# A change to a kernel

A Trainium2 kernel in Tile. Each change is traced through the code before it is run; then its result is given, and at the end why.

## The inputs

The reference program's inputs, by name, type and shape:

~~~text
x: float32 [32, 64, 128]
ctx_1024: float32 [32, 1601, 128]
mask_BxS2_ik0: int32 [32, 1601]
mask_1x1xSxS2_bk1: bool [1, 1, 64, 1601]
mask_BxSxS2_bk1: bool [32, 64, 1601]
L0_xattn_Wq: float32 [128, 128]
L0_xattn_bq: float32 [128]
L0_xattn_Wk: float32 [128, 128]
L0_xattn_bk: float32 [128]
L0_xattn_Wv: float32 [128, 128]
L0_xattn_bv: float32 [128]
L0_attn_W_to: float32 [64, 128]
L0_attn_log_decay: float32 [32]
L0_attn_frequencies: float32 [32]
L0_attn_W_from: float32 [128, 64]
L0_attn_ln1_g: float32 [128]
L0_attn_ln1_b: float32 [128]
L0_attn_ln3_g: float32 [128]
L0_attn_ln3_b: float32 [128]
L0_attn_W_ffn1: float32 [512, 128]
L0_attn_b_ffn1: float32 [512]
L0_attn_W_ffn2: float32 [128, 512]
L0_attn_b_ffn2: float32 [128]
L0_ffn_Wg: float32 [128, 16]
L0_ffn_w1: float32 [16, 128, 512]
L0_ffn_w2: float32 [16, 512, 128]
L1_xattn_Wq: float32 [128, 128]
L1_attn_W_attn: float32 [128, 256]
L1_attn_b_attn: float32 [256]
L1_attn_W_k2: float32 [128, 128]
L1_attn_b_k2: float32 [128]
L1_attn_W_proj: float32 [128, 128]
L1_attn_b_proj: float32 [128]
L1_ffn_uzman_embeddings: float32 [8, 128]
L1_ffn_W1: float32 [8, 128, 512]
L1_ffn_b1: float32 [8, 512]
L1_ffn_W2: float32 [8, 512, 128]
L1_ffn_b2: float32 [8, 128]
L1_ffn_onbellek_durumu: float32 [8]
L2_xattn_W_q: float32 [128, 128]
L2_xattn_W_k: float32 [128, 128]
L2_xattn_W_v: float32 [128, 128]
L2_xattn_W_o: float32 [128, 128]
L2_attn_W_in: float32 [512, 128]
L2_attn_conv_w: float32 [256, 1, 4]
L2_attn_conv_b: float32 [256]
L2_attn_W_x: float32 [96, 256]
L2_attn_W_dt: float32 [256, 64]
L2_attn_b_dt: float32 [256]
L2_attn_log_A: float32 [256, 16]
L2_attn_D_param: float32 [256]
L2_attn_W_out: float32 [128, 256]
L2_attn_ln_w: float32 [128]
L2_attn_ln_b: float32 [128]
L2_ffn_W_base: float32 [128, 128]
L2_ffn_b_base: float32 [128]
L2_ffn_Wd1: float32 [8, 128, 32]
L2_ffn_bd1: float32 [8, 32]
L2_ffn_Wd2: float32 [8, 32, 128]
L2_ffn_bd2: float32 [8, 128]
L2_ffn_Wa_down: float32 [8, 128, 64]
L2_ffn_ba_down: float32 [8, 64]
L2_ffn_Wa_up: float32 [8, 64, 128]
L2_ffn_ba_up: float32 [8, 128]
L3_xattn_Wq: float32 [128, 128]
L3_xattn_bq: float32 [128]
L3_xattn_Wk: float32 [128, 128]
L3_xattn_bk: float32 [128]
L3_xattn_Wv: float32 [128, 128]
L3_xattn_bv: float32 [128]
L3_attn_w_qkv: float32 [384, 128]
L3_attn_w_out: float32 [128, 128]
L3_ffn_w_gate: float32 [352, 128]
L3_ffn_w_up: float32 [352, 128]
L3_ffn_w_down: float32 [128, 352]
~~~

## The kernel

This version passes the check below. Parts that the changes do not touch are left out, as marked.

~~~python
import heapq
import math
from contextlib import ExitStack
import concourse.bass as bass
import concourse.tile as tile
from concourse import mybir
from concourse.masks import make_identity
F32 = mybir.dt.float32
F16 = mybir.dt.float16
BF16 = mybir.dt.bfloat16
I32 = mybir.dt.int32
U8 = mybir.dt.uint8
AF = mybir.ActivationFunctionType
ALU = mybir.AluOpType
AX = mybir.AxisListType
B, S, D, S2 = 32, 64, 128, 1601
NG = 4
GT = 4
KB0 = 1201
KC, NKC = 100, 4
KW = KC * NKC
NEG = -1.0e9
EPS = 1e-5
CH, NCHUNK = 128, 23
SLOT = {"L0_attn": "wbig", "L2_ffn": "wbig", "L0_xattn": "wx1", "L3_xattn": "wx1", "gates": "wgt", "L3_attn": "wgt"}
SIZES = [(64, 32), (512, 11), (1024, 6), (2048, 14), (4112, 11)]
SKEW = (4, 100, 14, 60)
def _blobs(i):
    import numpy as np
    T = lambda a: np.swapaxes(a, -1, -2)
    col = lambda v: v.reshape(-1, 128).T
    row = lambda v: np.broadcast_to(v.reshape(1, -1), (128, v.size))
    def pad(a):
        o = np.zeros((128,) + a.shape[1:], a.dtype)
        o[:a.shape[0]] = a
        return o
    chunk = lambda a: a.reshape(-1, 128, a.shape[-1]).swapaxes(0, 1)
    L = {}
    for x in ("L0_xattn", "L3_xattn"):
        L[x] = dict(WqT=T(i[x + "_Wq"]), WkT=T(i[x + "_Wk"]), Wv=i[x + "_Wv"], bq=col(i[x + "_bq"]), bk=col(i[x + "_bk"]), bv=row(i[x + "_bv"]))
    x = "L0_attn_"
    q4 = lambda a: np.tile(a, (4,) + (1,) * (a.ndim - 1))
    L["L0_attn"] = dict(w1=T(i[x + "W_ffn1"]), w2=chunk(T(i[x + "W_ffn2"])), g1=col(i[x + "ln1_g"]), b1=col(i[x + "ln1_b"]), g3=col(i[x + "ln3_g"]),
                        b3=col(i[x + "ln3_b"]), bf1=col(i[x + "b_ffn1"]), bf2=row(i[x + "b_ffn2"]), wf=np.tile(T(i[x + "W_from"]), (2, 1)),
                        wto=q4(i[x + "W_to"].reshape(2, 32, 128).swapaxes(0, 1)), ld=q4(i[x + "log_decay"].reshape(32, 1)), fr=q4(i[x + "frequencies"].reshape(32, 1)))
    x = "L1_ffn_"
    L["gates"] = dict(wg=i["L0_ffn_Wg"], wq1=i["L1_xattn_Wq"], wq1T=T(i["L1_xattn_Wq"]), emb=pad(i[x + "uzman_embeddings"]), on=row(i[x + "onbellek_durumu"]), b2=pad(i[x + "b2"]))
    x = "L1_attn_"
    L["L1_attn"] = dict(wa=i[x + "W_attn"], wk2=i[x + "W_k2"], wp=i[x + "W_proj"], ba=col(i[x + "b_attn"]), bk2=col(i[x + "b_k2"]), bp=row(i[x + "b_proj"]))
    x = "L2_xattn_"
    L["L2_xattn"] = {c: T(i[x + "W_" + c]) for c in "qkvo"}
    x = "L2_attn_"
    L["L2_attn"] = dict(win=T(i[x + "W_in"]), wx=chunk(T(i[x + "W_x"])), wdt=pad(T(i[x + "W_dt"])), wout=chunk(T(i[x + "W_out"])),
                        cw=chunk(i[x + "conv_w"].reshape(256, 4)), cb=col(i[x + "conv_b"]), bdt=col(i[x + "b_dt"]), dp=col(i[x + "D_param"]),
                        lw=col(i[x + "ln_w"]), lb=col(i[x + "ln_b"]), la=chunk(i[x + "log_A"]))
    x = "L2_ffn_"
    wd2 = np.zeros((2, 128, 4, 128), np.float32)
    for e in range(8):
        wd2[e // 4, 32 * (e % 4):32 * (e % 4) + 32, e % 4] = i[x + "Wd2"][e]
    L["L2_ffn"] = dict(wb=i[x + "W_base"], bb=row(i[x + "b_base"]), wd1=i[x + "Wd1"].swapaxes(0, 1), wd2=wd2.swapaxes(0, 1), bd1=col(i[x + "bd1"]),
                       wad=i[x + "Wa_down"].swapaxes(0, 1), bad=col(i[x + "ba_down"]), wau=chunk(i[x + "Wa_up"].reshape(512, 128)), bau=pad(i[x + "ba_up"]))
    L["L3_attn"] = dict(wqkv=T(i["L3_attn_w_qkv"]), wout=T(i["L3_attn_w_out"]))
    f = (1.0 / 10000.0 ** (np.arange(4, dtype=np.float32) / np.float32(4))).astype(np.float32)
    ang = (np.arange(S, dtype=np.float32)[None, :] * f[np.arange(D) % 4][:, None]).astype(np.float32)
    rot = np.zeros((D, D), np.float32)
    for c in range(D):
        rot[c + 4 if c % 8 < 4 else c - 4, c] = -1.0 if c % 8 < 4 else 1.0
    L["L3_attn"].update(rope=np.stack([np.cos(ang), np.sin(ang)], 1).astype(np.float32), rot=rot)
    x = "L3_ffn_"
    p352 = lambda a: np.concatenate([a, np.zeros((32, 128), a.dtype)]).reshape(3, 128, 128).swapaxes(0, 1)
    L["L3_ffn"] = dict(wg=p352(i[x + "w_gate"]), wu=p352(i[x + "w_up"]), wd=i[x + "w_down"])
    out = {}
    for k, d in L.items():
        at, n, parts = {}, 0, []
        for m, a in d.items():
            a = np.asarray(a).reshape(128, -1)
            at[m] = (n, a.shape[1])
            n += a.shape[1]
            parts.append(a)
        out[k] = (np.ascontiguousarray(np.concatenate(parts, 1)), at)
    return out
def layout(i):
# ... lines 83 to 88 left out
    E = 16
    o["moe0"] = np.concatenate([i["L0_ffn_w1"], i["L0_ffn_w2"].reshape(E, 4, 128, 128).swapaxes(1, 2).reshape(E, 128, 512)], 2)
    E = 8
    o["moe1"] = np.concatenate([i["L1_ffn_W1"], i["L1_ffn_W2"].reshape(E, 4, 128, 128).swapaxes(1, 2).reshape(E, 128, 512),
                                i["L1_ffn_b1"].reshape(E, 4, 128).swapaxes(1, 2)], 2).reshape(E * 128, 1028)
    o["bd2"] = i["L2_ffn_bd2"].reshape(1, 1024)
    return {k: np.ascontiguousarray(v) for k, v in o.items()}, {k: at for k, (_, at) in blobs.items()}
class Net:
    sizes = SIZES
    def __init__(self, ctx, tc, A, at, out):
        self.tc, self.nc, self.A, self.at, self.out = tc, tc.nc, A, at, out
        self.c = ctx.enter_context(tc.tile_pool(name="const", bufs=1))
        self.w = ctx.enter_context(tc.tile_pool(name="work", bufs=2))
        self.pp = ctx.enter_context(tc.tile_pool(name="psum", bufs=2, space=bass.MemoryType.PSUM))
        self.dr = ctx.enter_context(tc.tile_pool(name="dram", bufs=1, space=bass.MemoryType.DRAM))
        self._n = 0
        self._blob = {}
        self.free = {}
        self.done = set()
    def nm(self, s):
        self._n += 1
        return f"{s}_{self._n}"
    def ps(self, shape=(128, 512), dt=F32):
        return self.pp.tile(list(shape), dt, tag="ps", name=self.nm("ps"), bufs=6)
    def pl(self):
        return self.pp.tile([128, 512], F32, tag="pl", name=self.nm("pl"), bufs=2)
    def t(self, name, shape, dt=F32):
        n = 1
        for s in shape[1:]:
            n *= s
        n *= {F32: 4, I32: 4, F16: 2, BF16: 2, U8: 1}[dt]
        for size, bufs in self.sizes:
            if n <= size:
                el = {F32: 4, I32: 4, F16: 2, BF16: 2, U8: 1}[dt]
                return self.w.tile(list(shape), dt, tag=f"c{size}", name=self.nm(name), bufs=bufs)
        raise ValueError(name)
    def ct(self, tag, shape, dt=F32, slot=None, bufs=None):
        return self.c.tile(list(shape), dt, tag=slot or tag, name=self.nm(tag), **({"bufs": bufs} if bufs else {}))
    def mm(self, out, lhsT, rhs, start=True, stop=True, **kw):
        return self.nc.tensor.matmul(out, lhsT, rhs, start=start, stop=stop, **kw)
    def take(self, kind):
        while not self.free[kind]:
            yield 1
        return self.free[kind].pop(0)
    def give(self, kind, a):
        self.free[kind].append(a)
    def after(self, *marks):
        while not self.done.issuperset(marks):
            yield 1
    def mark(self, m):
        self.done.add(m)
        yield 0
    def blob(self, L):
        if L not in self._blob:
            a = self.A["w_" + L]
            tl = self.ct("w_" + L, list(a.shape), slot=SLOT.get(L))
            self.nc.sync.dma_start(tl, a)
            self._blob[L] = {k: tl[:, s:s + n] for k, (s, n) in self.at[L].items()}
        return self._blob[L]
    def init(self):
        nc = self.nc
        self.ident = self.ct("ident", [128, 128])
# ... lines 151 to 161 left out
    def store(self, g):
        self.nc.sync.dma_start(self.out[g * 512:(g + 1) * 512, :].rearrange("(j p) d -> p j d", p=128), self.x[g])
# ... lines 164 to 176 left out
    def center(self, x, mv, r, name="y"):
        nc = self.nc
        nb = self.t("lnnb", [128, GT])
        nc.vector.scalar_tensor_tensor(nb, mv[:, :, 0], -1.0, r, ALU.mult, ALU.mult)
        y = self.t(name, [128, GT, D])
        for j in range(GT):
            nc.scalar.activation(y[:, j, :], x[:, j, :], AF.Identity, bias=nb[:, j:j + 1], scale=r[:, j:j + 1])
        yield 1
        return y
    def ln(self, x, name="y"):
        mv, r = yield from self.stats(x)
        return (yield from self.center(x, mv, r, name=name))
    def ln2(self, x):
        nc = self.nc
        mv, r = yield from self.stats(x)
        y = yield from self.center(x, mv, r)
        q = self.t("lnq", [128, 3, GT])
        nc.vector.tensor_tensor(q[:, 0], r, r, ALU.mult)
        nc.vector.tensor_tensor(q[:, 0], q[:, 0], mv[:, :, 1], ALU.mult)
        nc.vector.tensor_scalar_add(q[:, 0], q[:, 0], EPS)
        nc.gpsimd.tensor_tensor(q[:, 1], q[:, 0], self.mhalf[:, 0:1].to_broadcast([128, GT]), ALU.pow)
        yield 1.3
        nc.vector.tensor_tensor(q[:, 2], q[:, 1], r, ALU.mult)
        return y, (yield from self.center(x, mv, q[:, 2], name="y2"))
    def tr(self, y, n=GT):
        p = self.ps()
        for j in range(n):
            self.nc.tensor.transpose(p[:, j * 128:(j + 1) * 128], y[:, j, :], self.ident)
        return p
    def yT(self, y, g=None, b=None, name="yT"):
        p = self.tr(y)
        o = self.t(name, [128, 512])
        if g is None:
            self.nc.scalar.copy(o, p)
        else:
            self.nc.scalar.activation(o, p, AF.Identity, bias=b, scale=g)
        yield 1.6
        return o
    def r3(self, a):
        return a.rearrange("p (j d) -> p j d", j=GT)
# ... lines 217 to 229 left out
    def mask0_pre(self):
        nc = self.nc
        mi = self.t("mi", [B, KW], I32)
        nc.sync.dma_start(mi, self.A["mask0"][:, KB0:KB0 + KW])
        self.mneg = self.ct("mneg", [B, KW], BF16)
        nc.vector.tensor_scalar(self.mneg, mi, 0, NEG, ALU.is_equal, ALU.mult)
        self.identb = self.ct("identb", [B, B], BF16)
        nc.vector.tensor_copy(self.identb, self.ident[0:B, 0:B])
    def mask3_pre(self):
        nc = self.nc
        self.negid = self.ct("negid", [128, 128], BF16)
        nc.vector.tensor_scalar(self.negid, self.ident, NEG, None, ALU.mult)
    def xattn1(self, L, g):
        nc, A = self.nc, self.A
# ... lines 244 to 255 left out
        nc.scalar.activation(zT, pz, AF.Identity, bias=m1[:, 128:129])
# ... lines 257 to 263 left out
        UN = self.t("UN", [128, GT, D])
        for j in range(GT):
# ... lines 266 to 284 left out
            P = self.t("P", [128, KW])
# ... lines 286 to 292 left out
            PT = self.t("PT", [KC, 512])
# ... lines 294 to 302 left out
        UT = yield from self.yT(UN)
# ... lines 304 to 308 left out
    def l0_attn_pre(self):
# ... lines 310 to 333 left out
        R = self.l0R = self.ct("l0R", [128, 128])
# ... lines 335 to 344 left out
    def l0_attn_a(self, g):
        nc = self.nc
        w = self.blob("L0_attn")
        y, y2 = yield from self.ln2(self.x[g])
        self.Y[g] = y
        hT = yield from self.yT(y2, w["g1"], w["b1"])
        o, q = 64 * (g % 2), g // 2
        if q not in self.scU:
            self.scU[q] = self.pl()
        self.mm(self.scU[q].rearrange("p (s b) -> p s b", b=8)[o:o + 64], self.wrT, hT.rearrange("p (b s) -> p s b", s=64), start=True, stop=False, skip_group_check=True)
        yield 1
    def l0_scan(self, q):
        nc = self.nc
        O = self.scO[q] = self.t("scO", [128, 8, 64])
        U = self.scU.pop(q)
        for s in range(64):
            u = U[:, 8 * s:8 * s + 8]
            if s > 0:
                self.mm(u, self.l0R, O[:, :, s - 1], start=False, stop=True, skip_group_check=True)
            nc.vector.tensor_scalar(O[:, :, s], u, 10.0, -10.0, ALU.min, ALU.max)
            yield 0.6
    def l0_attn_b(self, g):
        nc = self.nc
        w = self.blob("L0_attn")
        Y = self.Y.pop(g)
# ... lines 370 to 394 left out
    def moe_pre(self):
        nc = self.nc
        self.yd = self.dr.tile([B * S, D], F32, name=self.nm("yd"))
        self.eo = self.dr.tile([16 * 128, D], F32, name=self.nm("eo"))
        self.ydh = [self.dr.tile([B * S // 2, D], F32, name=self.nm("ydh")) for _ in range(2)]
        self.eoh = [self.dr.tile([NCHUNK * CH, D], F32, name=self.nm("eoh")) for _ in range(2)]
# ... lines 401 to 418 left out
        nc.gpsimd.iota(self.col, pattern=[[1, 128]], base=0, channel_multiplier=0, allow_small_or_imprecise_dtypes=True)
    def to_dram(self, yd, g, y):
        self.nc.sync.dma_start(yd[g * 512:(g + 1) * 512, :].rearrange("(j p) d -> p j d", p=128), y)
    def fetch(self, name, src, idx):
        r = self.t(name, [128, D])
        self.nc.gpsimd.indirect_dma_start(out=r, out_offset=None, in_=src, in_offset=bass.IndirectOffsetOnAxis(ap=idx, axis=0))
        return r
# ... lines 426 to 433 left out
        pl = self.ps()
# ... lines 435 to 438 left out
    def l0_ffn(self):
        nc, A = self.nc, self.A
        E, C, NT = 16, 128, 16
        lg, eo = self.lg, self.eo
# ... lines 443 to 445 left out
        be = lambda a: a.unsqueeze(2).to_broadcast([128, E, NT])
        g1 = self.t("gts", [128, 12, NT])
        mx, gs, gate, mw, loc, base, val, gv = (g1[:, i] for i in range(8))
# ... lines 449 to 471 left out
        inv = self.t("ginv", [128, E], I32)
# ... lines 473 to 514 left out
    def l1_xattn_pre(self):
        nc = self.nc
        w = self.blob("gates")
        p = self.ps()
        self.mm(p[:, 0:128], w["wq1"], w["wq1"])
        self.l1m = self.ct("l1m", [128, 128])
        nc.scalar.activation(self.l1m, p[:, 0:128], AF.Copy, scale=1.0 / math.sqrt(D))
        msk = self.ct("l1msk", [128, 2, 64])
        nc.gpsimd.memset(msk, 0.0)
        nc.gpsimd.affine_select(msk, msk, pattern=[[-64, 2], [-1, 64]], compare_op=ALU.is_ge, fill=-1.0e30, base=0, channel_multiplier=1)
        nc.gpsimd.affine_select(msk[:, 0], msk[:, 0], pattern=[[0, 64]], compare_op=ALU.is_ge, fill=-1.0e30, base=63, channel_multiplier=-1)
        self.l1msk = msk.rearrange("p b k -> p (b k)")
    def l1_xattn(self, g):
        nc, A = self.nc, self.A
# ... lines 529 to 550 left out
        P = self.t("P1", [128, GT, 128])
# ... lines 552 to 555 left out
        PT = yield from self.yT(P, name="PT1")
# ... lines 557 to 562 left out
        UT = yield from self.yT(un)
# ... lines 564 to 568 left out
    NK, NX, NQ, NM = 4, 5, 3, 2
    def stacks(self, nk, nk2=0):
        for kind, n, order in (("K", nk, (0, 1)), ("K2", nk2, (1, 0))):
            self.free[kind] = [self.ct("KB", [98, 4, 512], F16, slot="kslot", bufs=self.NK) for _ in range(n)]
            for a in self.free[kind]:
                for r, z in enumerate(order):
                    self.nc.sync.dma_start(a[96 + r:97 + r], self.zo[z:z + 1].unsqueeze(1).to_broadcast([1, 4, 512]))
    def heads_pre(self):
# ... lines 577 to 580 left out
        self.zo = self.dr.tile([2, 512], F16, name=self.nm("zo"))
# ... lines 582 to 620 left out
    def split(self, p, bias, n, name):
        nc = self.nc
        HL = self.t(name, [128, 2, n], F16)
        if bias is None:
            nc.scalar.copy(HL[:, 0], p)
            nc.vector.tensor_tensor(HL[:, 1], p, HL[:, 0], ALU.subtract)
        else:
            nc.scalar.activation(HL[:, 0], p, AF.Identity, bias=bias)
            nc.vector.scalar_tensor_tensor(HL[:, 1], p, bias, HL[:, 0], ALU.add, ALU.subtract)
        return HL
    def restack(self, dst, HL, n, order, dram=None):
        nc = self.nc
        if dram is None:
            dram = self.dr.tile([128, 2, n], F16, name=self.nm("hl"))
            nc.sync.dma_start(dram, HL)
        for r, k in enumerate(order):
            nc.sync.dma_start(dst[32 * r:32 * r + 32], dram[:, k, :].rearrange("(j r) t -> r j t", j=4))
    def make_q(self, p, bias=None):
        HL = self.split(p, bias, 512, "qHL")
        yield 1.5
        BQ = yield from self.take("Q")
        self.restack(BQ, HL, 512, (0, 0, 1))
        return BQ
    def heads_q(self, BQ, j):
        QX = self.t("QX", [98, 2, 4, 4, 64], F16)
        for h in range(4):
            self.nc.vector.tensor_scalar(QX[0:97, :, :, h, :], BQ[:, :, j * 128:j * 128 + 128].rearrange("p j (b q) -> p b j q", q=64), self.HM[:, h:h + 1], None, ALU.mult)
        return QX
    def make_k(self, p, bias=None, kind="K"):
        HL = self.split(p, bias, 512, "kHL")
        yield 1.5
        KB = yield from self.take(kind)
        self.restack(KB, HL, 512, (0, 1, 0))
        return KB
    def put_max(self, dst, nmx):
        nc = self.nc
        n = nmx.shape[1] * 8
        pm = self.ps([n, 128], F16)
        nc.tensor.transpose(pm, nmx.rearrange("p b u -> p (b u)"), self.identh)
        ms = self.t("ms", [n, 128], F16)
        nc.scalar.copy(ms, pm)
        nc.sync.dma_start(dst, ms)
    def hv(self, a):
        return a.rearrange("p (h d) -> p h d", d=8)
# ... lines 665 to 717 left out
    def l1_attn(self, g):
# ... lines 719 to 726 left out
        BQ = yield from self.make_q(p, w["ba"][:, 0:1])
        p = self.ps()
        self.mm(p, w["wa"][:, 128:256], yT)
        KB = yield from self.make_k(p, w["ba"][:, 1:2])
# ... lines 731 to 734 left out
        O = self.t("O1", [128, GT, D])
        QX = self.heads_q(BQ, 0)
        for j in range(GT):
# ... lines 738 to 742 left out
            VX = yield from self.take("V")
# ... lines 744 to 751 left out
            VX = yield from self.take("V")
            for i in range(2):
                nc.scalar.copy(VX[64 * i:64 * i + 64, :, 16 * i:16 * i + 8], self.hv(pe[64 * i:64 * i + 64, 0:D]))
            O2 = self.t("O1j", [128, D])
            yield from self.heads_out(Es, VX, O2, nz=self.nz)
            nc.gpsimd.tensor_add(O[:, j, :], O1, O2)
            QX = Qn
# ... lines 759 to 767 left out
    def l1_ffn_pre(self):
# ... lines 769 to 780 left out
        p = self.ps()
        nc.tensor.transpose(p[:, 0:8], emb, self.ident[0:8, 0:8])
        nc.tensor.transpose(p[:, 8:16], eb, self.ident[0:8, 0:8])
        self.ebT = self.ct("ebT", [128, 16])
        nc.vector.tensor_copy(self.ebT, p[:, 0:16])
        self.sims = {}
        self.ons = self.ct("ons", [128, 8])
        nc.vector.tensor_scalar(self.ons, w["on"], 0.1, None, ALU.mult)
# ... lines 789 to 804 left out
    def l1_ffn(self, half):
        nc, A = self.nc, self.A
        w = self.blob("gates")
        yd, eo = self.ydh[half], self.eoh[half]
        E, NT = 8, 8
        T3 = [128, NT, E]
        bt = lambda a: a.unsqueeze(2).to_broadcast(T3)
        be = lambda a: a.unsqueeze(1).to_broadcast(T3)
        pv, nrm = self.sims.pop(half)
        g1 = self.t("l1g", [128, 16, NT])
# ... lines 815 to 823 left out
        def pick(src, mm_, order, oh):
            nc.vector.tensor_tensor(k, src, bt(mm_), ALU.is_equal)
            nc.vector.tensor_tensor(k, k, be(order), ALU.mult)
            nc.vector.tensor_reduce(m, k, AX.X, ALU.max)
            nc.vector.tensor_tensor(oh, k, bt(m), ALU.is_equal)
        sim = pv[:, :, 0:8]
        nc.vector.tensor_reduce(s1, sim, AX.X, ALU.min)
        pick(sim, s1, self.asc, o1)
        nc.vector.scalar_tensor_tensor(sc, o1, -1.0e30, sc, ALU.mult, ALU.add)
# ... lines 833 to 842 left out
        pre = self.t("l1pre", [128, E, NT], F16)
        nc.vector.tensor_tensor(pre, inc, oh, ALU.subtract)
        p = self.ps()
        self.mm(p[:, 0:E * NT], self.tri, fl(oh), start=True, stop=False)
# ... lines 847 to 850 left out
        cnt = self.t("l1cnt", [128, 4, E])
        nc.vector.tensor_scalar(cnt[:, 0], p[:, 128:136], float(CH - 1), 1.0 / CH, ALU.add, ALU.mult)
        ci = self.t("l1ci", [128, E], I32)
        nc.vector.tensor_scalar(cnt[:, 0], cnt[:, 0], 0.5 - 0.5 / CH, None, ALU.subtract)
        nc.vector.tensor_copy(ci, cnt[:, 0])
        nc.vector.tensor_copy(cnt[:, 1], ci)
        nc.vector.tensor_tensor_scan(cnt[:, 2], self.onesh[:, 0:E], cnt[:, 1], 0.0, ALU.mult, ALU.add)
        nc.vector.tensor_tensor(cnt[:, 3], cnt[:, 2], cnt[:, 1], ALU.subtract)
        nc.vector.tensor_scalar(cnt[:, 3], cnt[:, 3], float(CH), None, ALU.mult)
        ps_ = self.t("l1ps", [128, E, NT])
        nc.vector.tensor_tensor(ps_, p[:, 0:E * NT].rearrange("p (e t) -> p e t", t=NT), cnt[:, 3].unsqueeze(2).to_broadcast([128, E, NT]), ALU.add)
        sl = self.t("l1sl", [128, 2, NT])
        for i, o in enumerate((oa, ob)):
# ... lines 864 to 867 left out
        NB = NCHUNK * CH // 128
# ... lines 869 to 874 left out
        for i in range(2):
            qh = self.t("l1qh", [128, NT, NB], F16)
            nc.vector.tensor_tensor(qh, self.col[:, 0:NB].unsqueeze(1).to_broadcast([128, NT, NB]), pf[:, 1, i].unsqueeze(2).to_broadcast([128, NT, NB]), ALU.is_equal)
            nc.vector.tensor_tensor(qh, qh, self.tok[:, 0:NT].unsqueeze(2).to_broadcast([128, NT, NB]), ALU.mult)
            for t in range(NT):
                hot = self.t("hot", [128, 128], F16)
                nc.vector.tensor_scalar(hot, self.col, pf[:, 0, i, t:t + 1], None, ALU.is_equal)
                self.mm(pi[:, 0:NB], hot, qh[:, t], start=i == 0 and t == 0, stop=i == 1 and t == NT - 1)
        inv = self.t("l1inv", [128, NB], I32)
        nc.vector.tensor_copy(inv, pi[:, 0:NB])
        it = self.t("l1it", [1, NCHUNK, E])
        nc.gpsimd.iota(it, pattern=[[1, NCHUNK], [0, E]], base=0, channel_multiplier=0, allow_small_or_imprecise_dtypes=True)
        nc.vector.tensor_tensor(it, it, cnt[0:1, 2].unsqueeze(1).to_broadcast([1, NCHUNK, E]), ALU.is_ge)
        ee = self.t("l1ee", [1, NCHUNK])
        nc.vector.tensor_reduce(ee, it, AX.X, ALU.add)
        nc.vector.tensor_scalar(ee, ee, float(E - 1), 128.0, ALU.min, ALU.mult)
        ei = self.t("l1ei", [1, NCHUNK], I32)
        nc.vector.tensor_copy(ei, ee)
        nc.vector.tensor_tensor(s2, s2, s1, ALU.subtract)
        nc.scalar.activation(s2, s2, AF.Exp)
        nc.vector.tensor_scalar(s1, s2, 1.0, None, ALU.add)
        nc.vector.reciprocal(wa, s1)
        nc.vector.tensor_tensor(s2, s2, wa, ALU.mult)
        nc.vector.tensor_tensor(oa, oa, bt(wa), ALU.mult)
        nc.vector.tensor_tensor(ob, ob, bt(s2), ALU.mult)
        nc.vector.tensor_tensor(oa, oa, ob, ALU.add)
        yield 20
        for c in range(NCHUNK):
            wm = self.t("mw", [128, 1028])
            r = nc.sync.value_load(ei[0:1, c:c + 1], min_val=0, max_val=(E - 1) * 128)
            nc.sync.dma_start(wm, A["moe1"][bass.ds(r, 128), :])
            xs = self.fetch("mxs", yd[:, :], inv[:, c:c + 1])
            p = self.ps()
            nc.tensor.transpose(p[:, 0:128], xs, self.ident)
            xT = self.t("mxT", [128, 128])
            nc.vector.tensor_copy(xT, p[:, 0:128])
            yield 1
            h = self.t("mh", [128, 512])
            p = self.ps()
            for f in range(4):
                self.mm(p[:, f * 128:(f + 1) * 128], wm[:, f * 128:(f + 1) * 128], xT)
                nc.scalar.activation(h[:, f * 128:(f + 1) * 128], p[:, f * 128:(f + 1) * 128], AF.Gelu, bias=wm[:, 1024 + f:1025 + f])
            yield 1
            p = self.ps()
            for f in range(4):
                self.mm(p[:, 0:128], h[:, f * 128:(f + 1) * 128], wm[:, 512 + f * 128:640 + f * 128], start=f == 0, stop=f == 3)
            if c % 2 == 0:
                o = self.t("mo", [128, 2, 128])
            nc.vector.tensor_copy(o[:, c % 2], p[:, 0:128])
            if c % 2 == 1 or c == NCHUNK - 1:
                nc.sync.dma_start(eo[(c - c % 2) * CH:(c + 1) * CH, :].rearrange("(e p) d -> p e d", p=128), o[:, 0:c % 2 + 1])
            yield 1
        for r in range(2):
            x = self.x[2 * half + r]
            pw = self.ps()
            for j in range(GT):
                nc.tensor.transpose(pw[0:8, j * 128:(j + 1) * 128], oa[:, r * GT + j, :], self.ident)
            wT = self.t("l1wT", [8, 512])
            nc.vector.tensor_copy(wT, pw[0:8, :])
            p = self.ps()
            for j in range(GT):
                self.mm(p[:, j * 128:(j + 1) * 128], wT[:, j * 128:(j + 1) * 128], w["b2"][0:8])
            nc.vector.tensor_add(x, self.r3(p), x)
            yield 1
            for j in range(GT):
                t = r * GT + j
                for i, wt in enumerate((wa, s2)):
                    q = self.fetch("mr", eo[:, :], si[:, i, t:t + 1])
                    nc.vector.scalar_tensor_tensor(x[:, j, :], q, wt[:, t:t + 1], x[:, j, :], ALU.mult, ALU.add)
                yield 2
    def l2_xattn_pre(self):
        nc, A = self.nc, self.A
# ... lines 947 to 953 left out
        mn = self.t("m1n", [1, 2])
        nc.vector.tensor_reduce(mn[:, 0:1], mu, AX.X, ALU.min)
        nc.vector.tensor_scalar(mn[:, 1:2], mn[:, 0:1], 60000.0, -60000.0, ALU.mult, ALU.add)
        nc.vector.tensor_scalar(rows[:, 0], mu, mn[:, 1:2], None, ALU.mult)
        self.krow = self.dr.tile([2, KW], F16, name="krow")
        nc.sync.dma_start(self.krow.unsqueeze(0), rows)
        self.kD = [self.dr.tile([96, 4, KW], F16, name=f"kD{b}") for b in range(B)]
        self.vD = [self.dr.tile([KC, NKC, 16, 9], F32, name=f"vD{b}") for b in range(B)]
    def l2_stacks(self):
        KX = [self.ct("KX", [98, 4, KW], F16, slot="xslot", bufs=self.NX) for _ in range(self.NX)]
        for a in KX:
            self.nc.sync.dma_start(a[96:98], self.krow.unsqueeze(1).to_broadcast([2, 4, KW]))
        self.free["X"] = KX
        self.free["L2"] = [0, 1]
    def l2_kv(self, t):
        nc, A = self.nc, self.A
# ... lines 970 to 972 left out
        HL = self.t("kxHL", [128, 2, 2, KW], F16)
        for i in range(2):
            pk = self.ps()
            self.mm(pk[:, 0:KW], w["k"], cT[:, i, :])
            nc.scalar.copy(HL[:, 0, i], pk[:, 0:KW])
            nc.vector.tensor_tensor(HL[:, 1, i], pk[:, 0:KW], HL[:, 0, i], ALU.subtract)
            yield 1
        for i in range(2):
            for r, k in enumerate((0, 1, 0)):
                nc.sync.dma_start(self.kD[2 * t + i][32 * r:32 * r + 32].rearrange("r j k -> j r k"), HL[:, k, i])
            V = self.vk[i]
            pv = self.ps()
            for c in range(NKC):
                self.mm(pv[0:KC, c * 128:(c + 1) * 128], cT[:, i, c * KC:(c + 1) * KC], w["v"])
            nc.scalar.copy(V[:, :, :, 0:8], pv[0:KC, :].rearrange("p (c h d) -> p c h d", h=16, d=8))
            nc.sync.dma_start(self.vD[2 * t + i], V)
            yield 1
    def l2_xattn(self, g):
# ... lines 991 to 999 left out
        BQ = yield from self.make_q(p)
        O = self.t("O1", [128, GT, D])
        yield 5
        kxs, vns, pos, QXs = {}, {}, {}, {}
        def loads(b):
            kx = yield from self.take("X")
            nc.sync.dma_start(kx[0:96], self.kD[8 * g + b])
            vn = self.w.tile([KC, NKC, 16, 9], F32, tag="vn", name=self.nm("vn"), bufs=self.NX)
            nc.sync.dma_start(vn, self.vD[8 * g + b])
            kxs[b], vns[b] = kx, vn
# ... lines 1010 to 1025 left out
        def stepB(b, c):
# ... lines 1027 to 1031 left out
            for z in range(2):
# ... lines 1033 to 1035 left out
                E = self.t("E", [128, 512])
                nc.scalar.activation(E[0:KC], pb[0:KC], AF.Exp, scale=sc)
                yield 0.6
                for h in range(8 * z, 8 * z + 8):
# ... lines 1040 to 1043 left out
            if i == 1 and c == NKC - 1:
                so = self.t("so2", [128, 512])
                nc.scalar.copy(so, po)
                pt = self.tr(so.rearrange("p (j t) -> p j t", j=4))
                v = pt.rearrange("p (h e) -> p h e", e=32)
                rs = self.t("rsh", [128, 16])
                nc.vector.reciprocal(rs, v[:, :, 8])
                nc.vector.tensor_tensor(self.hv(O[:, j, :]), v[:, :, 0:8], rs.unsqueeze(2).to_broadcast([128, 16, 8]), ALU.mult)
        LAG = 6
        yield from loads(0)
# ... lines 1054 to 1060 left out
        OT = yield from self.yT(O)
# ... lines 1062 to 1066 left out
    def l2_attn_pre(self):
        nc = self.nc
        w = self.blob("L2_attn")
        self.free["M"] = [0] * self.NM
        self.An = self.ct("l2A", [128, 2, 16])
        nc.scalar.activation(self.An, w["la"].rearrange("p (c n) -> p c n", c=2), AF.Exp)
        nc.vector.tensor_scalar(self.An, self.An, -1.0, None, ALU.mult)
        self.e32 = self.ct("e32", [96, 32], BF16)
        for r in range(3):
            nc.vector.tensor_copy(self.e32[32 * r:32 * r + 32], self.ident[32 * r:32 * r + 32, 32 * r:32 * r + 32])
    def l2_attn(self, g):
        nc = self.nc
        w = self.blob("L2_attn")
        wx = w["wx"].rearrange("p (c n) -> p c n", c=2)
        wout = w["wout"].rearrange("p (c n) -> p c n", c=2)
        cw = w["cw"].rearrange("p (c k) -> p c k", c=2)
        An = self.An
        x = self.x[g]
        turn = yield from self.take("M")
        y, y2 = yield from self.ln2(x)
        xnT = yield from self.yT(y2, w["lw"], w["lb"])
        nc.gpsimd.tensor_add(x, x, y)
        u = self.t("su", [128, 2, 512])
        for c in range(2):
            p = self.ps()
            self.mm(p, w["win"][:, c * 128:(c + 1) * 128], xnT)
            xp = p.rearrange("p (b s) -> p b s", s=64)
            a = self.t("cva", [128, 8, 64])
            nc.scalar.activation(a, xp, AF.Copy, scale=cw[:, c, 3:4])
            for k in range(1, 4):
                nc.vector.scalar_tensor_tensor(a[:, :, k:], xp[:, :, :64 - k], cw[:, c, 3 - k:4 - k], a[:, :, k:], ALU.mult, ALU.add)
            nc.scalar.activation(u[:, c, :], a.rearrange("p b s -> p (b s)"), AF.Silu, bias=w["cb"][:, c:c + 1])
            yield 4
        p = self.ps()
        for c in range(2):
            self.mm(p[0:96, :], wx[:, c, :], u[:, c, :], start=c == 0, stop=c == 1)
        dl = self.t("sdl", [64, 512])
        nc.scalar.copy(dl, p[0:64, :])
        st = self.t("sst", [96, 512], BF16)
        r1 = self.t("sr1", [32, 512])
        nc.scalar.copy(st[0:32], p[64:96, :])
        nc.vector.tensor_tensor(r1, p[64:96, :], st[0:32], ALU.subtract)
        nc.scalar.copy(st[32:64], r1)
        nc.vector.tensor_tensor(st[64:96], r1, st[32:64], ALU.subtract)
        yield 3
        dt = self.t("sdt", [128, 2, 512])
        e = self.t("sp1", [128, 2, 512])
        v = self.t("sp2", [128, 2, 512])
        for c in range(2):
            p = self.ps()
            self.mm(p, w["wdt"][0:64, c * 128:(c + 1) * 128], dl)
            nc.vector.tensor_scalar(e[:, c], p, w["bdt"][:, c:c + 1], 0.0, ALU.add, ALU.min)
            yield 1.5
        nc.scalar.activation(e, e, AF.Exp)
        nc.vector.tensor_scalar(v, e, 1.0, None, ALU.add)
        nc.scalar.activation(dt, v, AF.Ln)
        nc.vector.scalar_tensor_tensor(v, v, 1.0, e, ALU.subtract, ALU.subtract)
        nc.vector.tensor_tensor(dt, dt, v, ALU.subtract)
        nc.vector.tensor_scalar(dt, dt, 0.001, 0.001, ALU.add, ALU.max)
        nc.vector.tensor_scalar(dt, dt, 0.1, None, ALU.min)
        du = self.t("sdu", [128, 2, 512])
        nc.vector.tensor_tensor(du, dt, u, ALU.mult)
        nc.vector.memset(dt.rearrange("p c (b s) -> p (c b) s", s=64)[:, :, 0:1], 1.0e30)
        ya = self.t("sya", [128, 2, 512])
        for c in range(2):
            nc.vector.tensor_scalar(ya[:, c, :], u[:, c, :], w["dp"][:, c:c + 1], None, ALU.mult)
        yield 8
        b2 = lambda a: a.unsqueeze(1).to_broadcast([128, 2, 512])
        f = lambda a: a.rearrange("p c t -> p (c t)")
        for n in range(16):
            pB = self.pl()
            self.mm(pB, self.e32[:, n:n + 1].to_broadcast([96, 128]), st)
            dA = self.t("sdA", [128, 2, 512])
            for c in range(2):
                nc.scalar.activation(dA[:, c, :], dt[:, c, :], AF.Exp, scale=An[:, c, n:n + 1])
            h = self.t("sh", [128, 2, 512])
            nc.vector.tensor_tensor(h, du, b2(pB), ALU.mult)
            pC = self.pl()
            self.mm(pC, self.e32[:, 16 + n:17 + n].to_broadcast([96, 128]), st)
            nc.vector.tensor_tensor_scan(f(h), f(dA), f(h), 0.0, ALU.mult, ALU.add)
            nc.vector.tensor_tensor(h, h, b2(pC), ALU.mult)
            nc.gpsimd.tensor_tensor(ya, ya, h, ALU.add)
            yield 4
        for c in range(2):
            p = self.ps()
            self.mm(p, w["win"][:, 256 + c * 128:384 + c * 128], xnT)
            sz = self.t("sz", [128, 512])
            nc.scalar.activation(sz, p, AF.Silu)
            nc.vector.tensor_tensor(ya[:, c, :], ya[:, c, :], sz, ALU.mult)
            yield 1.5
        self.give("M", turn)
        p = self.ps()
        for j in range(GT):
            for c in range(2):
                self.mm(p[:, j * 128:(j + 1) * 128], ya[:, c, j * 128:(j + 1) * 128], wout[:, c, :], start=c == 0, stop=c == 1)
        nc.vector.tensor_add(x, self.r3(p), x)
        yield 5
    def l2_ffn_pre(self):
        nc, A = self.nc, self.A
        w = self.blob("L2_ffn")
        E = 8
        self.b2k = self.ct("l2b2k", [3, 1024], BF16)
        for i in range(2):
# ... lines 1170 to 1173 left out
            nc.vector.tensor_copy(b2s[:, 0], bd2)
            nc.vector.tensor_tensor(r1, bd2, b2s[:, 0], ALU.subtract)
            nc.vector.tensor_copy(b2s[:, 1], r1)
            nc.vector.tensor_tensor(b2s[:, 2], r1, b2s[:, 1], ALU.subtract)
            for r in range(3):
                nc.sync.dma_start(self.b2k[r:r + 1, i * 512:(i + 1) * 512], b2s[:, r, :])
# ... lines 1180 to 1187 left out
        self.es = self.ct("l2es", [E, 4, 2, 64], F16)
        nc.vector.tensor_copy(self.es.rearrange("p i e r -> p (i e) r"), self.ident[0:8, 0:8].unsqueeze(2).to_broadcast([8, 8, 64]))
    def l2_ffn(self, g):
        nc = self.nc
        w = self.blob("L2_ffn")
        E = 8
# ... lines 1194 to 1199 left out
        for i in range(2):
            p = self.ps()
            self.mm(p, w["wd1"][:, 128 * i:128 * i + 128], yT)
            nc.scalar.activation(h[:, i, :], p, AF.Relu, bias=w["bd1"][:, i:i + 1])
            yield 1
        ls = self.t("l2ls", [128, GT, E])
        for j in range(GT):
            for i in range(2):
# ... lines 1208 to 1210 left out
                df = self.t("l2df", [128, 4, 128])
                nc.vector.tensor_tensor(df, p.rearrange("p (e d) -> p e d", e=4), y[:, j, :].unsqueeze(1).to_broadcast([128, 4, 128]), ALU.subtract)
                scr = self.t("l2sc", [128, 128])
                for e in range(4):
                    nc.scalar.activation(scr, df[:, e, :], AF.Square, accum_out=ls[:, j, 4 * i + e:4 * i + e + 1])
                yield 1.2
        pl = self.ps()
# ... lines 1218 to 1220 left out
        nc.vector.tensor_copy(lt[:, 0], pl[0:8, 0:8])
        nc.tensor.transpose(pl[0:8, 16:24], lt[:, 0], self.ident[0:8, 0:8])
        m = self.t("l2m", [8, 2])
        nc.vector.tensor_copy(lt[:, 0], pl[0:8, 16:24])
        nc.vector.tensor_reduce(m[:, 0:1], lt[:, 0], AX.X, ALU.min)
        nc.vector.tensor_scalar(lt[:, 1], lt[:, 0], m[:, 0:1], None, ALU.is_equal)
        nc.vector.tensor_tensor(lt[:, 1], lt[:, 1], self.desc[0:8, 8:16], ALU.mult)
        nc.vector.tensor_reduce(m[:, 1:2], lt[:, 1], AX.X, ALU.max)
        nc.vector.tensor_scalar(lt[:, 2], lt[:, 1], m[:, 1:2], None, ALU.is_equal)
        nc.tensor.transpose(pl[0:8, 32:40], lt[:, 2], self.ident[0:8, 0:8])
        oh = self.t("l2oh", [8, 8])
        ohh = self.t("l2ohh", [8, 8], F16)
# ... lines 1233 to 1238 left out
        oht = self.t("l2oht", [8, 8, 64])
        nc.vector.tensor_copy(oht, oh.unsqueeze(2).to_broadcast([8, 8, 64]))
        yield 4
        a = []
        bs = lambda q: q.rearrange("p (b s) -> p b s", s=64)
        for i in range(4):
            p = self.ps()
            self.mm(p, w["wad"][:, 128 * i:128 * i + 128], yT)
            a.append(self.t("ffa", [128, 512]))
            nc.scalar.activation(a[i], p, AF.Relu, bias=w["bad"][:, i:i + 1])
            nc.gpsimd.tensor_tensor(bs(a[i]), bs(a[i]), mk[:, i, :].unsqueeze(2).to_broadcast([128, 8, 64]), ALU.mult)
            yield 1.2
        p = self.ps()
# ... lines 1252 to 1260 left out
    def l3_attn_pre(self):
# ... lines 1262 to 1264 left out
        for i in range(2):
            nc.tensor.transpose(pt[:, i * 128:(i + 1) * 128], w["wqkv"][:, i * 128:(i + 1) * 128], self.ident)
        wn = self.t("l3wn", [128, 256])
        nc.vector.tensor_copy(wn, pt[:, 0:256])
# ... lines 1269 to 1273 left out
    def l3_attn(self, g):
# ... lines 1275 to 1280 left out
        for i in range(2):
            r = [self.t("ra", [128, 8, 64]), self.t("rb", [128, 8, 64])]
            for z, wt in enumerate((w["wqkv"], self.l3wr)):
                q = self.ps()
                self.mm(q, wt[:, i * 128:(i + 1) * 128], yT)
                nc.vector.tensor_tensor(r[z], q.rearrange("p (b s) -> p b s", s=64), cs[:, z, :].unsqueeze(1).to_broadcast([128, 8, 64]), ALU.mult)
                yield 0.9
            nc.gpsimd.tensor_tensor(r[0], r[0], r[1], ALU.add)
            rr = r[0].rearrange("p b s -> p (b s)")
            qk.append((yield from (self.make_q if i == 0 else self.make_k)(rr)))
        pv = self.ps()
        for j in range(GT):
            self.mm(pv[:, j * 128:(j + 1) * 128], yT[:, j * 128:(j + 1) * 128], w["wqkv"][:, 256:384])
        vs = self.t("vs", [128, GT, D])
        nc.scalar.copy(vs, self.r3(pv))
        yield 4
        O = self.t("O1", [128, GT, D])
        QX = self.heads_q(qk[0], 0)
        for j in range(GT):
# ... lines 1300 to 1303 left out
            VX = yield from self.take("V")
# ... lines 1305 to 1307 left out
            QX = Qn
        self.give("Q", qk[0])
        self.give("K", qk[1])
        OT = yield from self.yT(O)
# ... lines 1312 to 1333 left out
    TIL = ((0, 128), (128, 128), (256, 96))
    def l3_ffn_pre(self):
# ... lines 1336 to 1340 left out
        N = 352
# ... lines 1342 to 1356 left out
    def l3_ffn(self, g):
        nc = self.nc
        N = 352
# ... lines 1360 to 1388 left out
def run(*gens):
    for g in gens:
        for _ in g:
            pass
def chain(*gens):
    for g in gens:
        yield from g
def merge(*pairs):
    heap = [(start, i, g) for i, (start, g) in enumerate(pairs)]
    heapq.heapify(heap)
    while heap:
        at, i, g = heapq.heappop(heap)
        for step in g:
            heapq.heappush(heap, (at + step, i, g))
            break
class General(Net):
    sizes = [(64, 24), (512, 12), (1024, 8), (2048, 12), (4112, 10), (8192, 7)]
    NK, NQ = 2, 1
    KBS = [(i * 128, min(128, S2 - i * 128)) for i in range(13)]
    KCS = [(i * 512, min(512, S2 - i * 512)) for i in range(4)]
    def spill(self):
        self.xd = self.dr.tile([B * S, D], F32, name=self.nm("xd"))
        for g in range(NG):
            self.nc.sync.dma_start(self.xd[g * 512:(g + 1) * 512, :].rearrange("(j p) d -> p j d", p=128), self.x[g])
    def fill(self):
        for g in range(NG):
            self.nc.sync.dma_start(self.x[g], self.xd[g * 512:(g + 1) * 512, :].rearrange("(j p) d -> p j d", p=128))
    def head(self, b):
        nc, A = self.nc, self.A
# ... lines 1418 to 1436 left out
    def weigh(self, P, n, vn):
        nc = self.nc
        PT = self.t("gPT", [128, 13, n])
        for c0 in range(0, 13, 4):
# ... lines 1441 to 1449 left out
    def tail(self, b, x, U, w):
        nc = self.nc
        p = self.ps()
        nc.tensor.transpose(p[:, 0:S], U, self.ident[0:S, 0:S])
        UT = self.t("gyT", [128, S])
        nc.scalar.copy(UT, p[:, 0:S])
        o = self.ps()
        self.mm(o[0:S, 0:D], UT, w)
        nc.vector.tensor_add(x, o[0:S, 0:D], x)
        nc.sync.dma_start(self.xd[bass.ds(b * S, S), :], x)
    def dense1(self, L):
        nc, A = self.nc, self.A
# ... lines 1462 to 1464 left out
        with self.tc.For_i(0, B, 1) as b:
# ... lines 1466 to 1495 left out
            U = self.t("gU", [S, D])
# ... lines 1497 to 1500 left out
    def dense_heads(self):
        nc, A = self.nc, self.A
        w = self.blob("L2_xattn")
        self.spill()
        HH = self.t("gHH", [128, 16])
# ... lines 1506 to 1513 left out
        HQ = self.ct("gHQ", [128, 16])
        nc.vector.tensor_copy(HQ, HH)
        with self.tc.For_i(0, B, 1) as b:
# ... lines 1517 to 1519 left out
            QM = self.t("gQM", [128, 16, S])
            nc.vector.tensor_tensor(QM, p[:, 0:S].unsqueeze(1).to_broadcast([128, 16, S]), HQ.unsqueeze(2).to_broadcast([128, 16, S]), ALU.mult)
            KT = self.t("gKT", [128, S2])
# ... lines 1523 to 1526 left out
            V = self.t("gV", [128, 13, D])
# ... lines 1528 to 1531 left out
            O = self.t("gO", [S, D])
# ... lines 1533 to 1555 left out
    nc, A = n.nc, n.A
# ... lines 1557 to 1568 left out
    def words(src, P, nt, at):
        m = big("um", [P, nt, 1604], U8)
        nc.vector.memset(m.bitcast(I32)[:, :, 0:1], 0x01010101)
        nc.sync.dma_start(m[:, :, 3:1604], src)
        mn = n.t("umn", [P, 2, nt])
        for i, (k0, k1) in enumerate(((0, 301), (301, 401))):
            nc.vector.tensor_reduce(mn[:, i], m.bitcast(F32)[:, :, k0:k1], AX.X, ALU.min)
        nc.vector.tensor_scalar(f[0:P, at:at + nt], mn[:, 0], one[0:P], None, ALU.is_lt)
        nc.vector.tensor_scalar(f[0:P, at + nt:at + 2 * nt], mn[:, 1], one[0:P], None, ALU.is_ge)
        return m
# ... lines 1579 to 1629 left out
def emit(tc, A, at, out, stages=range(12), force=None, skew=None):
    global SKEW
    SKEW = skew or SKEW
# ... lines 1633 to 1637 left out
        on = lambda k, f: f if k in stages else (lambda g: iter(()))
# ... lines 1639 to 1654 left out
        def first(g):
            yield from on(0, lambda g: n.xattn1("L0_xattn", g))(g)
            if 1 in stages:
                yield from n.l0_attn_a(g)
                yield from n.mark(("a", g))
                yield from n.after(("s", g // 2))
                yield from n.l0_attn_b(g)
            yield from on(2, n.l0_ffn_gate)(g)
        def scan(q):
            if 1 in stages:
                yield from n.after(("a", 2 * q), ("a", 2 * q + 1))
                yield from n.l0_scan(q)
                yield from n.mark(("s", q))
# ... lines 1668 to 1703 left out
        def mix():
            for h in range(2):
                if 5 in stages:
                    yield from n.after(("r", 2 * h), ("r", 2 * h + 1))
                    yield from n.l1_ffn(h)
                    yield from n.mark(("f", h))
            if 10 in stages:
                n.l3_attn_pre()
            yield from n.mark("p")
# ... lines 1713 to 1717 left out
def kernel(**inputs):
# ... lines 1719 to 1721 left out
    arrays, at = layout({k: np.asarray(v) for k, v in inputs.items()})
    nc = bacc.Bacc("TRN2", target_bir_lowering=False, num_devices=1)
    A, named = {}, {}
    for k, a in arrays.items():
        named[f"in_{k}"] = a
        A[k] = nc.dram_tensor(f"in_{k}", a.shape, mybir.dt.from_np(a.dtype), kind="ExternalInput").ap()
    out = nc.dram_tensor("out", (B * S, D), F32, kind="ExternalOutput").ap()
# ... lines 1729 to 1733 left out
~~~

## The check

Each version is built for the chip and then run in the instruction-level simulator with its race detector on. The run must end, and the outputs must be finite and agree with the reference within bounds. A version can fail by a data race, a semaphore race, a deadlock, NaN or inf, wrong values, a read of memory that it has not written, or a refusal by the build. The simulator fills memory that was never written with NaN and refuses most reads of bytes that still belong to an earlier tile. Tile gives a tile its slot at its first write; tiles of one tag take their slots in the order in which the code first writes them, while other ready work may be reordered; a deadlock over slots is found when the kernel is built. The race detector takes semaphore waits and drains, with what follows from them, as order. Queue order serves between TensorE's matmuls and transposes, except in the row-tile case below; on another engine it does not order a compute instruction's write after an earlier compute instruction's read, whatever the distance. It also counts as data races, when nothing orders them, two engines on one PSUM bank and 32-partition quadrant, reads included; two matmuls from different row tiles of one tiling mode into one bank and quadrant; and two Pool instructions in which different Q7 cores both read or both write the same 16 partitions, the cores being counted from each operand's start partition. A wait on an engine's compute instruction covers its earlier compute instructions. Most reads of SBUF or PSUM bytes last written under another tensor's name are refused, padding included.

## Change 1, to the kernel above

~~~diff
--- before.py
+++ after.py
@@ -24,7 +24,7 @@
 CH, NCHUNK = 128, 23
 SLOT = {"L0_attn": "wbig", "L2_ffn": "wbig", "L0_xattn": "wx1", "L3_xattn": "wx1", "gates": "wgt", "L3_attn": "wgt"}
 SIZES = [(64, 32), (512, 11), (1024, 6), (2048, 14), (4112, 11)]
-SKEW = (4, 100, 14, 60)
+SKEW = (4, 50, 14, 60)
 def _blobs(i):
     import numpy as np
     T = lambda a: np.swapaxes(a, -1, -2)
@@ -899,31 +899,36 @@
         nc.vector.tensor_tensor(ob, ob, bt(s2), ALU.mult)
         nc.vector.tensor_tensor(oa, oa, ob, ALU.add)
         yield 20
-        for c in range(NCHUNK):
-            wm = self.t("mw", [128, 1028])
-            r = nc.sync.value_load(ei[0:1, c:c + 1], min_val=0, max_val=(E - 1) * 128)
-            nc.sync.dma_start(wm, A["moe1"][bass.ds(r, 128), :])
-            xs = self.fetch("mxs", yd[:, :], inv[:, c:c + 1])
+        for c0 in range(0, NCHUNK, 2):
+            n = min(2, NCHUNK - c0)
+            h = self.t("mh", [128, 2, 4, 128])
+            wms = []
+            for i in range(n):
+                c = c0 + i
+                wm = self.t("mw", [128, 1028])
+                wms.append(wm)
+                q = nc.sync.value_load(ei[0:1, c:c + 1], min_val=0, max_val=(E - 1) * 128)
+                nc.sync.dma_start(wm, A["moe1"][bass.ds(q, 128), :])
+                xs = self.fetch("mxs", yd[:, :], inv[:, c:c + 1])
+                p = self.ps()
+                nc.tensor.transpose(p[:, 0:128], xs, self.ident)
+                xT = self.t("mxT", [128, 128])
+                nc.vector.tensor_copy(xT, p[:, 0:128])
+                yield 1
+                p = self.ps()
+                for f in range(4):
+                    self.mm(p[:, f * 128:(f + 1) * 128], wm[:, f * 128:(f + 1) * 128], xT)
+                nc.vector.tensor_tensor(h[:, i], p.rearrange("p (f t) -> p f t", f=4), wm[:, 1024:1028].unsqueeze(2).to_broadcast([128, 4, 128]), ALU.add)
+                yield 1
+            nc.scalar.activation(h[:, 0:n], h[:, 0:n], AF.Gelu)
             p = self.ps()
-            nc.tensor.transpose(p[:, 0:128], xs, self.ident)
-            xT = self.t("mxT", [128, 128])
-            nc.vector.tensor_copy(xT, p[:, 0:128])
-            yield 1
-            h = self.t("mh", [128, 512])
-            p = self.ps()
-            for f in range(4):
-                self.mm(p[:, f * 128:(f + 1) * 128], wm[:, f * 128:(f + 1) * 128], xT)
-                nc.scalar.activation(h[:, f * 128:(f + 1) * 128], p[:, f * 128:(f + 1) * 128], AF.Gelu, bias=wm[:, 1024 + f:1025 + f])
-            yield 1
-            p = self.ps()
-            for f in range(4):
-                self.mm(p[:, 0:128], h[:, f * 128:(f + 1) * 128], wm[:, 512 + f * 128:640 + f * 128], start=f == 0, stop=f == 3)
-            if c % 2 == 0:
-                o = self.t("mo", [128, 2, 128])
-            nc.vector.tensor_copy(o[:, c % 2], p[:, 0:128])
-            if c % 2 == 1 or c == NCHUNK - 1:
-                nc.sync.dma_start(eo[(c - c % 2) * CH:(c + 1) * CH, :].rearrange("(e p) d -> p e d", p=128), o[:, 0:c % 2 + 1])
-            yield 1
+            for i in range(n):
+                for f in range(4):
+                    self.mm(p[:, i * 128:(i + 1) * 128], h[:, i, f], wms[i][:, 512 + f * 128:640 + f * 128], start=f == 0, stop=f == 3)
+            o = self.t("mo", [128, 2, 128])
+            nc.vector.tensor_copy(o[:, 0:n], p[:, 0:n * 128].rearrange("p (i d) -> p i d", d=128))
+            nc.sync.dma_start(eo[c0 * CH:(c0 + n) * CH, :].rearrange("(e p) d -> p e d", p=128), o[:, 0:n])
+            yield 2
         for r in range(2):
             x = self.x[2 * half + r]
             pw = self.ps()
@@ -1087,16 +1092,23 @@
         xnT = yield from self.yT(y2, w["lw"], w["lb"])
         nc.gpsimd.tensor_add(x, x, y)
         u = self.t("su", [128, 2, 512])
+        sz = self.t("sz", [128, 2, 512])
         for c in range(2):
             p = self.ps()
             self.mm(p, w["win"][:, c * 128:(c + 1) * 128], xnT)
             xp = p.rearrange("p (b s) -> p b s", s=64)
-            a = self.t("cva", [128, 8, 64])
-            nc.scalar.activation(a, xp, AF.Copy, scale=cw[:, c, 3:4])
+            a = u[:, c, :].rearrange("p (b s) -> p b s", s=64)
+            nc.scalar.activation(a, xp, AF.Identity, bias=w["cb"][:, c:c + 1], scale=cw[:, c, 3:4])
             for k in range(1, 4):
                 nc.vector.scalar_tensor_tensor(a[:, :, k:], xp[:, :, :64 - k], cw[:, c, 3 - k:4 - k], a[:, :, k:], ALU.mult, ALU.add)
-            nc.scalar.activation(u[:, c, :], a.rearrange("p b s -> p (b s)"), AF.Silu, bias=w["cb"][:, c:c + 1])
-            yield 4
+            yield 3
+        for c in range(2):
+            p = self.ps()
+            self.mm(p, w["win"][:, 256 + c * 128:384 + c * 128], xnT)
+            nc.scalar.copy(sz[:, c, :], p)
+        nc.scalar.activation(u, u, AF.Silu)
+        nc.scalar.activation(sz, sz, AF.Silu)
+        yield 3
         p = self.ps()
         for c in range(2):
             self.mm(p[0:96, :], wx[:, c, :], u[:, c, :], start=c == 0, stop=c == 1)
@@ -1127,7 +1139,7 @@
         du = self.t("sdu", [128, 2, 512])
         nc.vector.tensor_tensor(du, dt, u, ALU.mult)
         nc.vector.memset(dt.rearrange("p c (b s) -> p (c b) s", s=64)[:, :, 0:1], 1.0e30)
-        ya = self.t("sya", [128, 2, 512])
+        ya = u
         for c in range(2):
             nc.vector.tensor_scalar(ya[:, c, :], u[:, c, :], w["dp"][:, c:c + 1], None, ALU.mult)
         yield 8
@@ -1147,13 +1159,8 @@
             nc.vector.tensor_tensor(h, h, b2(pC), ALU.mult)
             nc.gpsimd.tensor_tensor(ya, ya, h, ALU.add)
             yield 4
-        for c in range(2):
-            p = self.ps()
-            self.mm(p, w["win"][:, 256 + c * 128:384 + c * 128], xnT)
-            sz = self.t("sz", [128, 512])
-            nc.scalar.activation(sz, p, AF.Silu)
-            nc.vector.tensor_tensor(ya[:, c, :], ya[:, c, :], sz, ALU.mult)
-            yield 1.5
+        nc.vector.tensor_tensor(ya, ya, sz, ALU.mult)
+        yield 1.5
         self.give("M", turn)
         p = self.ps()
         for j in range(GT):
~~~

### Trace

1. Hunks in order.
   - `SKEW` second entry 100 → 50: start offsets of merged generators, used in left-out lines of `emit`.
   - `l1_ffn`: chunks in pairs. `mh` grows from 2048 B to 2·4·128·4 = 4096 B per partition, so from tag `c2048` to `c4112`. Two `mw` tiles (1028·4 = 4112 B, tag `c4112`) live together. The bias moves to a Vector add, Gelu runs in place, and both chunks' second products share one bank.
   - `l2_attn` head: `sz` becomes [128, 2, 512] F32 (4096 B, `c4112`) and is filled early. `cva` (2048 B) goes and the conv accumulates in `u`.
   - `ya = u` replaces the `sya` tile.
   - Tail: the gate's matmul and Silu go, and one multiply by `sz` remains.

2. Pair loop indices. c0 = 0: n = 2, chunks 0 and 1, `eo[0:256]`. c0 = 10: chunks 10 and 11, rows 1280 to 1536. c0 = 22: n = min(2, 1) = 1, chunk 22, rows 2816 to 2944 = 23·128. In the last trip `h[:, 0:1]`, `p[:, 0:128]` and `o[:, 0:1]` are read and all are written. The register is renamed `q`; the later `q = self.fetch("mr", ...)` rebinds it before use. No fault in indices.

3. Gelu bias. Before: bias `wm[:, 1024 + f]` per f. Now `wm[:, 1024:1028].unsqueeze(2)` is added to p viewed as (f, t), the same value in the same place. The Vector add has one PSUM input (p) and one SBUF input, which the Trainium skill's PSUM page allows. Four `start` products in one bank are each complete before the next begins; clearing bits keeps data. The values agree.

4. Second product. `p[:, i * 128:(i + 1) * 128]` for i = 0 runs f = 0..3 to its stop before i = 1 starts. Does the start for i = 1 spoil i = 0? It clears bits over the bank but leaves the data, and group 0 gets no further matmul. The copy reads exactly n·128 written columns. Closed.

5. Conv in `u`. `scalar.activation(a, xp, AF.Identity, bias=cb, scale=cw3)` writes all 512 columns of `u[:, c]`; three Vector taps add from PSUM `xp`, with one PSUM tensor input and `a` in place at identical addresses. The later Silu over `u` has no bias, since cb is already in the sum. Mathematically equal. `u` is first read after both halves are written.

6. `sz`. Both halves come from `scalar.copy(sz[:, c, :], p)` before `activation(sz, sz, AF.Silu)`. The same win columns, 256 + 128c to 384 + 128c, are used. The multiply at the end covers both halves. Values hold.

7. `ya = u`. Does anything need the old u after it is scaled by `dp`? `du = dt * u` comes earlier in code and on the same tracked tile; the loop reads du, dt, dA, h and ya only. `tensor_scalar` in place is at equal addresses. No wrong value.

8. Slots of `c4112`: 11, unchanged, while three tiles were added to it. First writes follow code order, so a deadlock arises when a new first write finds all 11 slots held by tiles whose last use depends on that write or on further first writes of the tag. Live tiles in one `l2_attn`, before, in the n loop: dt, du, ya held across `yield 4`, plus dA and h within the step (3 held, 5 at peak; u, e, v are finished). Now: u (as ya), sz, dt, du held, so 4, and 6 at peak. In the softplus section: u, sz, e, v, dt = 5.

9. Two at once. `self.free["M"] = [0] * self.NM` with NM = 2 admits two groups. Before: 3 + 3 + 2 = 8, leaving 3 for all else. Now: 4 + 4 + 2 = 10, leaving 1. dA and h must both exist for `tensor_tensor_scan(f(h), f(dA), f(h), ...)`, so dA cannot free before h has a slot. The pair alone fits.

10. What else holds `c4112` across a yield? `QX = [98, 2, 4, 4, 64]` F16 is 2048·2 = 4096 B, held through a heads stage, with `Qn` beside it in `l1_attn` and `l3_attn` (`QX = Qn`). `l2_xattn` keeps a dict `QXs`. `l2_ffn` writes `h[:, i, :]` from a 512-wide p in two halves; its allocation is not printed. `l1_ffn`: order wm0, h, wm1. After chunk 0's first yield 1 tile is held, after its second yield 2, then wm0, h, wm1 = 3 for two yields. Before it held only the wm, so 1.

11. Can one of these meet two scanning groups? `mix` runs `l1_ffn(0)`, marks ("f", 0), then `l1_ffn(1)`; that structure lets groups 0 and 1 go on to layer 2 while half 1 is still in its chunks. Chunk time is 11·6 + 4 = 70 steps after `yield 20`. One scan takes 16·4 = 64 steps, so both scans last long. If two scans meet a pair with 2 tiles held: 8 + 2 + 2 = 12 > 11. wm0 and h need wm1, a later write of the tag, and the scans need their own h: a cycle.

12. A second meeting: groups 2 and 3 are admitted to `l2_xattn` by `self.free["L2"] = [0, 1]`, two at once, after half 1 ends. Groups 0 and 1 may then be in their scans. Each `l2_xattn` holds at least one QX while its head steps run: 8 + 2 + 2 = 12 again. A third: `l3_attn` of an early group holds QX and Qn while groups 2 and 3 scan, also 12. Under the old count the second and the third were each 10, which fits. The exact offsets and which generators are merged stand in left-out lines of `emit`, so no meeting is certain; halving the second `SKEW` entry alters when generators start, in a direction those lines would show.

13. Other tags. `c2048` loses mh, cva and the old sz; `xnT` is released sooner. `c1024` gets `mo` within one step. In PSUM `ps` has 6 slots and each new p is finished within its step. SBUF size is unchanged since no pool count changed. In `General` the tag has 10 slots; one `l2_attn` alone peaks at 6.

14. Engines: Scalar does the activations in place with one operand at equal addresses; Vector and Pool touch ya through tracked tiles, with Tile's waits between them. Pool's `ya` add has SBUF operands only. No race shown.

15. Weighing. Arithmetic, shapes, PSUM and ordering close. What remains is the slot budget of `c4112`, where two scanning groups now take 10 of 11 and three kinds of neighbour can hold two more. The first fault forecast is a slot deadlock at build, likely though dependent on the unseen merge. If it passes, the riskiest place is that same tag, saved only by offsets that keep the neighbours apart.

Verdict before the run: it deadlocks (chance of passing: 39 in 100).

### Result

The version deadlocked.

~~~text
DeadlockException: Deadlock detected!
Tile vn_2722_12349 (needed by I-12350, InstDMACopy from kernel.py::1013) is waiting for a slot of tag 'vn' of pool 'work' (bufs=5); all of that tag's slots are held by vn_2554_11664, vn_2562_11698, vn_2579_11756, vn_2625_11946, vn_2679_12157.
Tile pl_2706_12271 (needed by I-12272, InstMatmult from kernel.py::128) is waiting for a slot of tag 'pl' of pool 'psum' (bufs=2); all of that tag's slots are held by pl_2688_12205, pl_2691_12212.
Tile sh_2690_12210 (needed by I-12211, InstTensorTensor from kernel.py::1155) is waiting for a slot of tag 'c4112' of pool 'work' (bufs=11); all of that tag's slots are held by QX_2555_11666, QX_2602_11845, sdA_2689_12207, sdt_2313_10593, sdt_2661_12085, sdu_2332_10673, sdu_2680_12166, su_2242_10289, su_2599_11829, sz_2243_10290, sz_2600_11830.
If the tiles on a line above must be live at the same time, raise bufs= for their tag or give some of them another tag.
  line 1736, in kernel: with tile.TileContext(nc) as tc:
~~~

## Trying a fix

Steps 9 and 12 found this fault. In `c4112`, `su`, `sz`, `sdt` and `sdu` of two groups are eight slots, and `QX_2555`, `QX_2602` and `sdA_2689` fill eleven. `sh_2690` cannot enter; the `vn` and `pl` lines follow from it. A repair must take the long-held `sz` out of this tag.

~~~diff
--- before.py
+++ after.py
@@ -1093,5 +1093,5 @@
         nc.gpsimd.tensor_add(x, x, y)
         u = self.t("su", [128, 2, 512])
-        sz = self.t("sz", [128, 2, 512])
+        sz = [self.t("sz", [128, 512]) for _ in range(2)]
         for c in range(2):
             p = self.ps()
@@ -1106,7 +1106,8 @@
             p = self.ps()
             self.mm(p, w["win"][:, 256 + c * 128:384 + c * 128], xnT)
-            nc.scalar.copy(sz[:, c, :], p)
+            nc.scalar.copy(sz[c], p)
         nc.scalar.activation(u, u, AF.Silu)
-        nc.scalar.activation(sz, sz, AF.Silu)
+        for c in range(2):
+            nc.scalar.activation(sz[c], sz[c], AF.Silu)
         yield 3
         p = self.ps()
@@ -1160,5 +1161,6 @@
             nc.gpsimd.tensor_tensor(ya, ya, h, ALU.add)
             yield 4
-        nc.vector.tensor_tensor(ya, ya, sz, ALU.mult)
+        for c in range(2):
+            nc.vector.tensor_tensor(ya[:, c, :], ya[:, c, :], sz[c], ALU.mult)
         yield 1.5
         self.give("M", turn)
~~~

Each scan now holds three `c4112` tiles, so the reported meeting needs 6 + 2 + 2 = 10 of 11; with the three tiles of a chunk pair it is 11. Each scan holds two `c2048` tiles where `xnT` alone was held before, but `cva` and `mh` have left that tag of 14. SBUF is unchanged. The risk is a `c2048` shortage, or more `QX` tiles meeting under the new `SKEW`. A pass is more likely than not. Chance of passing: 69 in 100.

The patched version passed the check.

The pass shows that the reported meeting now fits, by the build and the simulated run; the patched version was not run on a chip. It cures the shortage: `sz` stays early, but in `c2048`. The patch gives up the single Silu and single multiply over both halves of `sz`. No run shown tells whether a three-tile chunk pair met two scans. "A repair must take the long-held `sz` out of this tag" is too strict: the message also allows a larger `bufs`, though whether SBUF has room for it is not shown. Of "the `vn` and `pl` lines follow from it", the printed loop bears out the `pl` part: `pB` is read by the multiply that writes `h`, and `pC` by a later one that needs that `h`. The `vn` part is likely only, as it rests on left-out lines.

## Why change 1 failed

The rule comes from the code and the message: a tag has a fixed `bufs`, and tiles that must be live together have to fit in it. Before the change the gate's tiles were written after the scan, 2048 B each, so `c4112` carried three long-held tiles per scanning group. The build stops while instructions are being ordered, so no program exists.

The trace in hindsight. Steps 9 and 12 decided it.

Step 8's "three tiles were added to it" holds only as tiles live at once: `mh`, `sz` and a second `mw`. As names, `mh` and `sz` are new to the tag; `mw`, 4112 B, was already there and `sya` left it. Step 10's list leaves out `kxHL`, 2·2·400·2 = 3200 B, which `l2_kv` holds in `c4112` across its yields; the message does not list it. Step 5 is false at "`u` is first read after both halves are written": the taps of the first half read `u` in place before the second half is written, which changes no value. Step 7's "reads du, dt, dA, h and ya only" leaves out `st`, `self.e32`, `An`, `pB` and `pC`; none of them is `u`, so its conclusion stands.

Step 12's QX lifetimes, and the meeting of groups in steps 11 and 12, rested on left-out lines. The result settles that two scans and two QX meet; whether one or two attention groups own the QX is not shown. The `mh` and `mw` meeting of step 11 is not shown by any run; the patched version keeps those tiles, and there the count would be 6 + 2 + 3 = 11 once the second `mw` is in, exactly the tag's slots.

To carry over. When a tile's first write moves ahead of a long yielding loop, or its size moves it to another tag, multiply the tiles held through that loop by the generators admitted at once, add the loop's own tiles and the neighbours' held ones, and compare with that tag's `bufs`.
